# A change to a kernel

A Trainium2 kernel in raw Bass. Each change is traced through the code before it is run; then its result is given, and at the end why.

## The inputs

From the reference program:

~~~python
kernel_name = 'mk_seq_postln_d2_jaxref_r8_0048f4'
~~~

The reference program's inputs, by name, type and shape:

~~~text
L0_attn_x: float32 [2, 1024, 128]
L0_attn_w_q: float32 [128, 1024]
L0_attn_w_kv: float32 [128, 2048]
L0_attn_w_out: float32 [1024, 128]
L0_attn_b_out: float32 [128]
L0_attn_scale: float32 [1, 16, 1, 1]
L0_ffn_gate_w: float32 [8, 128]
L0_ffn_wg: float32 [8, 512, 128]
L0_ffn_wu: float32 [8, 512, 128]
L0_ffn_wd: float32 [8, 128, 512]
L1_attn_a_log: float32 [128, 16]
L1_attn_b: float32 [128, 16]
L1_attn_c: float32 [128, 16]
L1_attn_dt_w: float32 [128, 128]
L1_attn_dt_b: float32 [128]
L1_attn_conv_w: float32 [128, 1, 3]
L1_attn_conv_b: float32 [128]
L1_ffn_router_w: float32 [8, 128]
L1_ffn_w_fc: float32 [8, 512, 128]
L1_ffn_w_proj: float32 [8, 128, 512]
L1_ffn_shared_fc: float32 [512, 128]
L1_ffn_shared_proj: float32 [128, 512]
~~~

## The kernel

This version passes the check below. Parts that the changes do not touch are left out, as marked.

~~~python
import concourse.bass as bass
from concourse import mybir
from contextlib import ExitStack
F32 = mybir.dt.float32
F16 = mybir.dt.float16
BF16 = mybir.dt.bfloat16
U32 = mybir.dt.uint32
ALU = mybir.AluOpType
ACT = mybir.ActivationFunctionType
AX = mybir.AxisListType.X
P = 128
B, S, D = 2, 1024, 128
# ... lines 13 to 19 left out
DS = 16
# ... lines 21 to 23 left out
def wait(eng, sem, count):
    if not isinstance(count, int) or count > 0:
        eng.wait_ge(sem, count)
# ... lines 27 to 53 left out
def before(place, s, n=PJ):
# ... lines 55 to 75 left out
class Constants:
    def __init__(self, nc, t, io, sb, sem):
        self.t, self.io = t, io
        self.al, self.ab, self.na, self.en, self.ln, self.mxa, self.bb, self.cc = (
            sb("c_" + n, [P, DS], F32) for n in ("al", "ab", "na", "en", "ln", "mxa", "bb", "cc"))
        self.int_iota = sb("int_iota", [P, TILES], mybir.dt.int32)
        self.s_loaded, self.s_down, self.s_zero, self.s_cleared, self.s_made, self.s_sum, self.s_exp = (
            sem(n) for n in ("c_loaded", "c_down", "c_zero", "c_cleared", "c_made", "c_sum", "c_exp"))
    def sync(self, eng):
        t, io = self.t, self.io
        loads = ((self.al[:, :], "a_log"), (self.bb[:, :], "b"), (self.cc[:, :], "c"), (t["dtw"][:, :], "dtwT"),
                 (t["dtb"][:, :], "dt_b"), (t["cvw"][:, :], "conv_w"), (t["cvb"][:, :], "conv_b"),
# ... lines 88 to 92 left out
        for b in range(B):
            eng.dma_start(t["xs"][b].rearrange("(j p) c -> p j c", p=P),
                          t["zero"][:, :].unsqueeze(1).to_broadcast([P, TILES, 2 * D])).then_inc(self.s_cleared, 16)
# ... lines 96 to 100 left out
    def gpsimd(self, eng):
        t = self.t
        eng.iota(self.int_iota[:, :], pattern=[[1, TILES]], base=0, channel_multiplier=0).then_inc(self.s_made, 1)
        eng.memset(t["ones16"][:, :], 1.0).then_inc(self.s_made, 1)
        eng.memset(t["ones"][:, :], 1.0).then_inc(self.s_made, 1)
        eng.memset(t["mask"][:, :, :], 0.0).then_inc(self.s_made, 1)
        eng.wait_ge(self.s_made, 4)
        eng.tensor_copy(t["iota"][:, :], self.int_iota[:, :]).then_inc(self.s_made, 1)
        eng.affine_select(out=t["tri16"][:, :], in_=t["ones16"][:, :], compare_op=ALU.is_gt, fill=0.0, base=0,
                          pattern=[[1, P]], channel_multiplier=-1).then_inc(self.s_made, 1)
        eng.wait_ge(self.s_made, 5)
        eng.tensor_scalar(t["starts"][:, :], t["iota"][:, 0:E], float(P), None, ALU.mult).then_inc(self.s_made, 1)
    def vector(self, eng):
# ... lines 114 to 120 stand in the diff
        eng.tensor_tensor(self.ab[:, :], self.al[:, :], self.na[:, :], ALU.min).then_inc(s_sum, 1)
# ... lines 122 to 129 stand in the diff
        eng.wait_ge(self.s_exp, 1)
        eng.activation(self.ln[:, :], self.en[:, :], ACT.Ln, bias=1.0).then_inc(self.s_exp, 1)
def attention(nc, io, t):
    es = ExitStack()
    sem = Semaphores(nc, "at")
    def sb(name, shape, dt):
        return es.enter_context(nc.sbuf_tensor(name, shape, dt))
    def ps(name, shape, dt):
        return es.enter_context(nc.psum_tensor(name, shape, dt))
    with es:
        w_hi = sb("w_hi", [P, H * QKV], F16)
# ... lines 141 to 216 left out
        def heads(eng, emit, constants=None):
# ... lines 218 to 241 left out
        def _(eng):
            for c in range(WCH):
                eng.dma_start(w_f32[:, chunk(c)], io["wqkv"][:, chunk(c)]).then_inc(s_w_loaded[c], 16)
                if c == 0:
# ... lines 246 to 248 left out
                    eng.dma_start(scl[:, :], io["scale"].partition_broadcast(P)).then_inc(s_loaded["scl"], 16)
# ... lines 250 to 384 left out
        def _(eng):
# ... lines 386 to 411 left out
            def exps(i, s):
# ... lines 413 to 417 left out
                eng.activation(Pr[:, n % PB, :, :], SC[s % 2][:, :, :], ACT.Exp,
                               bias=cur_nesc[:, b:b + 1],
                               scale=cur_esc[:, b:b + 1]).then_inc(s_exps, 1)
            def slot(i, s):
# ... lines 422 to 430 left out
                if s in UP_HIGH_AT and not ended(i):
                    high_up(i, UP_HIGH_AT.index(s))
# ... lines 433 to 461 left out
        def _(eng):
            def square_sums(h, hb, g):
                G, b = 4 * h + g, g % 2
                wait(eng, s_squares, 8 * h + 2 * g + 2)
                eng.tensor_reduce(ss[:, b, :, :], sq[:, b, :, :, :], AX, ALU.add).then_inc(s_square_sums, 1)
# ... lines 467 to 469 left out
            def normalize(h, hb, g):
# ... lines 471 to 476 left out
                eng.tensor_tensor(nrm[:, b, :, :, :], qk, rn[:, b, :, :].unsqueeze(3).to_broadcast([P, 4, 2, DH]),
                                  ALU.mult).then_inc(s_normalized, 1)
# ... lines 479 to 504 left out
            def start_residual():
                eng.wait_ge(s_loaded["x"], 32)
                eng.tensor_tensor(t["x"][:, :, :], t["x"][:, :, :],
                                  bout[:, :].unsqueeze(1).to_broadcast([P, NT, D]), ALU.add).then_inc(s_residual, 1)
            def read_out(i, s):
# ... lines 510 to 515 left out
                eng.tensor_reduce(osum[:, u % 2, :, :], parts, AX, ALU.add).then_inc(s_av_read, 1)
            def add_out(i, u):
                wait(eng, s_out_product, 8 * i + u + 1)
                acc = t["x"][:, 2 * u:2 * u + 2, :]
                eng.tensor_tensor(acc, acc, out_bank(i, u).rearrange("p (r c) -> p r c", r=2),
                                  ALU.add).then_inc(s_out_added, 1)
            def head_scale(b, h):
                wait(eng, s_exps, SLOTS * (h - 1))
                eng.tensor_copy(cur_esc[:, b:b + 1], esc[:, bass.ds(h, 1)]).then_inc(s_head_scale, 1)
                eng.tensor_scalar(cur_nesc[:, b:b + 1], esc[:, bass.ds(h, 1)], -1.0, None, ALU.mult).then_inc(
# ... lines 526 to 535 left out
            def slot(i, s):
# ... lines 537 to 553 left out
                if s in UP_LOW_AT and not ended(i):
                    low_up(i, UP_LOW_AT.index(s))
# ... lines 556 to 583 left out
        def _(eng):
            def divide(i, s):
# ... lines 586 to 589 left out
                eng.tensor_tensor(Ob[:, 2 * u:2 * u + 2, DH * b:DH * b + DH], osum[:, u % 2, :, :],
                                  rden[:, u % 4, :].unsqueeze(2).to_broadcast([P, 2, DH]), ALU.mult).then_inc(
# ... lines 592 to 644 left out
TB = NT // B
TILES = 23
SORTED = TILES * P
LAG2 = 2
CHUNK = 6
CHUNKS = 4
HR = 3
YR = 8
NEA = 4
DT_MIN = 0.001
DT_RANGE = 0.1 - 0.001
SHARED_0 = 2 * TILES
SPARSE_2 = SHARED_0 + TB
# ... lines 658 to 663 stand in the diff
            return phase, u - first
    return None
def sorted_before(u):
    return sum(sorted_tile(v) is not None for v in range(u))
def shared_tile(u):
    for b, first in enumerate((SHARED_0, SHARED_1)):
        if first <= u < first + TB:
            return b, u - first
# ... lines 672 to 677 stand in the diff
    es = ExitStack()
    sem = Semaphores(nc, "mx")
    with es:
        def sb(name, shape, dt):
            return es.enter_context(nc.sbuf_tensor(name, shape, dt))
        x, xs, ys = t["x"], t["xs"], t["ys"]
        xT = sb("xT", [P, T], F32)
        xl = sb("xl", [P, T], F16)
        w1h = sb("w1h", [P, (E + 1) * FF], F16)
        w1l = sb("w1l", [P, (E + 1) * FF], F16)
        wd1 = sb("wd1", [P, (E + 1) * FF], F32)
# ... lines 689 to 691 left out
        xg = sb("xg", [P, TILES, 2 * D], F16)
# ... lines 693 to 697 left out
        scratch = sb("scratch", [P, 3 + NEA, S], F32)
        xf, sg, us = scratch[:, 0, :], scratch[:, 1, :], scratch[:, 2, :]
        ea = scratch[:, 3:3 + NEA, :]
        stage = scratch[:, :, :].rearrange("p a s -> p (a s)")[:, 0:(E + 1) * FF]
        st = sb("st", [P, HR, S], F32)
        diag = sb("diag", [P, DS, P], F32)
# ... lines 704 to 718 left out
        past = sb("past", [1, TILES, E], F32)
        owner = sb("owner", [1, TILES], F32)
        at_w = sb("at_w", [1, B, TILES], mybir.dt.int32)
        AB = [es.enter_context(nc.psum_tensor(f"AB{i}", [P, 512], F32)) for i in range(2)]
        UB = [es.enter_context(nc.psum_tensor(f"UB{i}", [P, 512], F32)) for i in range(2)]
        YB = [es.enter_context(nc.psum_tensor(f"YB{i}", [P, 512], F32)) for i in range(2)]
# ... lines 725 to 728 left out
        (s_stats, s_mv, s_ve, s_rstd, s_nmr, s_rows, s_turned, s_xT, s_xl, s_state_added) = (
            sem(n) for n in ("stats", "mv", "ve", "rstd", "nmr", "rows", "turned", "xT", "xl", "state_added"))
# ... lines 731 to 737 left out
        s_split_high, s_split_low = sem("split_high"), sem("split_low")
        s_scattered = [sem(f"scattered{i}") for i in range(4)]
        s_gathered = [[sem(f"gathered{i}_{h}") for h in range(2)] for i in range(4)]
        s_sorted_loaded = [sem(f"sorted_loaded{c}") for c in range(CHUNKS)]
        s_y_stored = [sem(f"y_stored{r}") for r in range(YR)]
        (s_sorted_turned, s_sorted_read, s_gate_products, s_up_products, s_activated, s_hidden, s_squared,
         s_down_products, s_down_read, s_shared_added, s_combined, s_out) = (
            sem(n) for n in ("sorted_turned", "sorted_read", "gate_products", "up_products", "activated", "hidden",
                             "squared", "down_products", "down_read", "shared_added", "combined", "out"))
        (s_convolved, s_step_products, s_sigmoids, s_step_inputs, s_decays, s_states, s_state_products) = (
            sem(n) for n in ("convolved", "step_products", "sigmoids", "step_inputs", "decays", "states",
# ... lines 749 to 755 stand in the diff
        def _(eng):
            def load(ph, c):
                J = TILES * ph
                js = chunk_tiles(c)
                eng.wait_ge(s_scattered[ph], 16 * 2 * TB)
                wait(eng, s_sorted_turned, J - TILES + js.stop)
                rows = xs[ph % 2].rearrange("(j p) c -> p j c", p=P)
                eng.dma_start(xg[:, js, :], rows[:, js, :]).then_inc(s_sorted_loaded[c], 16)
            def store(ph, j):
                J = TILES * ph + j
# ... lines 766 to 772 stand in the diff
                    at = TB * b + 4 * h
                    eng.dma_start(rows[:, 4 * h:4 * h + 4, :], x[:, at:at + 4, :]).then_inc(s_out, 16)
            eng.dma_start(stage, io["up1"]).then_inc(s_w1_loaded, 16)
            eng.dma_start(wd1[:, :], io["wd1"]).then_inc(s_wd1_loaded, 16)
            for c in range(CHUNKS):
                load(0, c)
            for j in range(TILES):
                store(0, j)
                if j in (14, 17, 20):
                    load(1, (j - 14) // 3)
            load(1, 3)
            for j in range(TILES):
                store(1, j)
            for c in range(CHUNKS):
                load(2, c)
            for j in range(TILES):
                store(2, j)
            for c in range(CHUNKS):
                load(3, c)
            for j in range(TILES):
                store(3, j)
            for b in range(B):
                store_out(b)
            eng.wait_ge(s_out, 16 * 2 * B)
# ... lines 797 to 820 stand in the diff
                mm.then_inc(s_logits, 1)
            def ranks(ph):
                eng.wait_ge(s_mask, ph + 1)
                b = ph % 2
                mask = t["mask"][:, b, :]
                at = route_bank(ph)[:, TB * E:TB * E + (TB + 1) * E]
                n = (TB + 1) * E
                eng.matmul(at, t["tri16"][:, :], mask, start=True, stop=False, skip_group_check=True)
                for k in range(1, TB + 1):
                    mm = eng.matmul(at[:, E * k:n], t["ones16"][:, :], mask[:, 0:n - E * k], start=False, stop=k == TB,
                                    skip_group_check=True)
                mm.then_inc(s_ranks, 1)
            def sorted_turn(u):
                ph, j = sorted_tile(u)
                J = TILES * ph + j
# ... lines 836 to 856 left out
            def up_products(u):
                if sorted_tile(u):
                    load_offsets(u)
                    l, first = sorted_tile(u)[0] // 2, weight_at[u]
                    eng.wait_ge(s_sorted_read, sorted_before(u) + 1)
                    xh, xlo = xgT[:, u % HR, 0, :], xgT[:, u % HR, 1, :]
                else:
                    b, k = shared_tile(u)
                    l, first = 1, E * FF
                    eng.wait_ge(s_xl, 2 * b + 2)
                    cols = slice(S * b + P * k, S * b + P * k + P)
# ... lines 868 to 874 stand in the diff
                    o = AB[u % 2][:, P * c:P * c + P]
                    at = bass.ds((2 - l) * first + P * c, P)
                    eng.matmul(o, wh[:, at], xh, start=True, stop=False)
                    eng.matmul(o, wh[:, at], xlo, start=False, stop=False)
                    mm = eng.matmul(o, wl[:, at], xh, start=False, stop=True)
                mm.then_inc(s_gate_products, 1)
                if l == 0:
                    wait(eng, s_hidden, u - 1)
                    for c in range(NC):
                        o = UB[u % 2][:, P * c:P * c + P]
# ... lines 885 to 889 left out
            def down_products(u):
# ... lines 891 to 895 left out
                    eng.wait_ge(s_hidden, u + 1)
                else:
                    wait(eng, s_squared, u + 1 - 2 * TILES)
                if u == SHARED_0:
                    eng.wait_ge(s_wd1_loaded, 16)
                wait(eng, s_down_read, sorted_before(u))
                wait(eng, s_shared_added, shared_before(u))
                for c in range(NC):
                    mm = eng.matmul(DB[:, 0:D], hid[:, u % HR, P * c:P * c + P],
                                    wd[l][:, bass.ds(first + P * c, P)], start=c == 0, stop=c == NC - 1)
# ... lines 906 to 919 stand in the diff
                for k in range(TB):
                    mm = eng.matmul(YB[k // 4][:, P * (k % 4):P * (k % 4) + P], st[:, N % HR, P * k:P * k + P],
                                    diag[:, n, :], start=n == 0 and k % 4 == 0, stop=n == DS - 1 and k % 4 == 3,
                                    skip_group_check=True)
                mm.then_inc(s_state_products, 1)
            turn(0, 0)
            logits(0)
            turn(0, 1)
            logits(1)
            ranks(0)
            ranks(1)
            sorted_turn(0)
            for u in range(SHARED_0 + LAG2):
                if u + 1 < SHARED_0:
                    sorted_turn(u + 1)
                if u < SHARED_0:
# ... lines 936 to 954 stand in the diff
                if u < UNITS:
# ... lines 956 to 981 stand in the diff
                    eng.activation(xT[:, at:at + 512], turn_bank(l, b, h)[:, :], ACT.Copy).then_inc(s_xT, 1)
            def split_high(ph):
                l, b = ph // 2, ph % 2
                eng.wait_ge(s_rows, TB * (4 * l + b) + TB)
                eng.activation(split[:, b, :, 0:D], x[:, TB * b:TB * b + TB, :], ACT.Copy).then_inc(s_split_high, 1)
            def weights(ph):
                b = ph % 2
                eng.wait_ge(s_differences, ph + 1)
                eng.activation(ex[:, b, :], df[:, b, :], ACT.Exp).then_inc(s_exp, 1)
            def w1_high(e):
                eng.wait_ge(s_w1_loaded, 16)
                eng.activation(w1h[:, FF * e:FF * e + FF], stage[:, FF * e:FF * e + FF], ACT.Copy).then_inc(s_w1_high, 1)
            def sorted_read(u):
                J = sorted_before(u)
                eng.wait_ge(s_sorted_turned, J + 1)
                wait(eng, s_gate_products, u - 2)
                wait(eng, s_up_products, min(u - 2, 2 * TILES))
                eng.activation(xgT[:, u % HR, :, :].rearrange("p m s -> p (m s)"), XB[:, :].bitcast(F16)[:, 0:2 * P],
                               ACT.Copy).then_inc(s_sorted_read, 1)
            def activate(u):
                eng.wait_ge(s_gate_products, u + 1)
                if u < 2 * TILES:
                    wait(eng, s_hidden, u - 1)
                    eng.activation(act[:, u % 2, :], AB[u % 2][:, :], ACT.Silu).then_inc(s_activated, 1)
                    return
                eng.activation(act[:, u % 2, :], AB[u % 2][:, :], ACT.Relu).then_inc(s_activated, 1)
                eng.wait_ge(s_activated, u + 1)
                wait(eng, s_down_products, u - HR + 1)
                eng.activation(hid[:, u % HR, :], act[:, u % 2, :], ACT.Square).then_inc(s_squared, 1)
            def down_read(u):
                J = sorted_before(u)
                eng.wait_ge(s_down_products, u + 1)
                wait(eng, s_y_stored[J % YR], 16 * (J // YR))
                eng.activation(yb[:, J % YR, :], DB[:, 0:D], ACT.Copy).then_inc(s_down_read, 1)
            def sigmoids(b):
# ... lines 1017 to 1024 stand in the diff
                wait(eng, s_states, N - NEA + 1)
                eng.activation(ea[:, N % NEA, :], sg, ACT.Exp, bias=t["A_least"][:, n:n + 1],
                               scale=t["A_step"][:, n:n + 1]).then_inc(s_decays, 1)
            rows(0, 0)
            read(0, 0)
            split_high(0)
            rows(0, 1)
            read(0, 1)
            split_high(1)
            weights(0)
            weights(1)
            sorted_read(0)
            for u in range(SHARED_0 + LAG2):
                if u + 1 < SHARED_0:
                    sorted_read(u + 1)
                if u < SHARED_0:
                    activate(u)
                if u >= LAG2:
# ... lines 1043 to 1065 stand in the diff
                if u < UNITS:
# ... lines 1067 to 1082 stand in the diff
            rows(3, 1)
# ... lines 1084 to 1090 stand in the diff
                        if l in (1, 3):
                            eng.wait_ge(s_combined, 2 * TB * (l - 1 + b) + TB * h + 4 + k % 4 + 1)
                        if l == 2:
                            eng.wait_ge(s_state_added, 2 * b + h + 1)
                        eng.bn_stats(stats[:, b, k, :], x[:, TB * b + k, :]).then_inc(s_stats, 1)
                    for k in ks:
                        eng.wait_ge(s_stats, TB * n + k + 1)
                        eng.bn_aggr(mv[:, b, k, :], stats[:, b, k, :]).then_inc(s_mv, 1)
                    eng.wait_ge(s_mv, TB * n + 4 * h + 4)
# ... lines 1100 to 1106 stand in the diff
                    eng.scalar_tensor_tensor(out=nmr[:, b, hs], in0=mv[:, b, hs, 0], scalar=-1.0, in1=rstd[:, b, hs],
                                             op0=ALU.mult, op1=ALU.mult).then_inc(s_nmr, 1)
            def split_low(ph):
                b = ph % 2
                eng.wait_ge(s_split_high, ph + 1)
                eng.tensor_tensor(split[:, b, :, D:2 * D], x[:, TB * b:TB * b + TB, :], split[:, b, :, 0:D],
                                  ALU.subtract).then_inc(s_split_low, 1)
            def choose(ph):
                b = ph % 2
                lg = route_bank(ph)[:, 0:TB * E].rearrange("p (k e) -> p k e", e=E)
                eng.wait_ge(s_logits, ph + 1)
# ... lines 1118 to 1132 left out
                eng.tensor_tensor(t["mask"][:, b, 0:TB * E].rearrange("p (k e) -> p k e", e=E), hot[:, 0, :, :],
                                  hot[:, 1, :, :], ALU.add).then_inc(s_mask, 1)
            def probabilities(ph):
                b = ph % 2
                eng.wait_ge(s_exp, ph + 1)
                eng.tensor_scalar(e1[:, b, :], ex[:, b, :], 1.0, None, ALU.add).then_inc(s_denominator, 1)
# ... lines 1139 to 1141 left out
                eng.tensor_tensor(pk[:, b, 1, :], ex[:, b, :], pk[:, b, 0, :], ALU.mult).then_inc(s_second_weight, 1)
            def place(ph):
# ... lines 1144 to 1151 left out
                eng.tensor_reduce(tiles[:, :], over[:, :, :], AX, ALU.add).then_inc(s_tile_counts, 1)
                eng.wait_ge(s_tile_counts, ph + 1)
                eng.tensor_tensor_scan(cum[:, :], t["ones"][:, :], tiles[:, :], 0.0, ALU.mult,
                                       ALU.add).then_inc(s_tile_ends, 1)
# ... lines 1156 to 1158 left out
                eng.scalar_tensor_tensor(out=pos[:, :, :], in0=base[:, :].unsqueeze(1).to_broadcast([P, TB, E]),
                                         scalar=float(P), in1=rank, op0=ALU.mult, op1=ALU.add).then_inc(s_positions, 1)
                eng.wait_ge(s_positions, ph + 1)
                eng.tensor_tensor(prod[:, :, :, :], hot[:, :, :, :],
                                  pos[:, :, :].unsqueeze(1).to_broadcast([P, 2, TB, E]), ALU.mult).then_inc(
                                      s_products, 1)
                eng.wait_ge(s_products, ph + 1)
                eng.tensor_reduce(slot_values[:, :, :], prod[:, :, :, :], AX, ALU.add).then_inc(s_slot_values, 1)
                eng.wait_ge(s_slot_values, ph + 1)
                eng.tensor_copy(slots[:, b, :, :], slot_values[:, :, :]).then_inc(s_slots, 1)
                eng.tensor_tensor(past[:, :, :], cum[0:1, :].unsqueeze(1).to_broadcast([1, TILES, E]),
                                  t["iota"][0:1, 0:TILES].unsqueeze(2).to_broadcast([1, TILES, E]),
                                  ALU.is_le).then_inc(s_past, 1)
                eng.wait_ge(s_past, ph + 1)
                eng.tensor_reduce(owner[:, :], past[:, :, :], AX, ALU.add).then_inc(s_owners, 1)
                eng.wait_ge(s_owners, ph + 1)
                eng.tensor_scalar(at_w[:, b, :], owner[:, :], float(E - 1), float(FF), ALU.min,
                                  ALU.mult).then_inc(s_weight_offsets, 1)
# ... lines 1177 to 1180 left out
            def diagonal(n):
                eng.tensor_scalar(diag[:, n, :], t["ident32"][:, :], t["bc"][:, n:n + 1], None, ALU.mult).then_inc(
                    s_diag, 1)
            def hidden(u):
                eng.wait_ge(s_activated, u + 1)
                eng.wait_ge(s_up_products, u + 1)
                wait(eng, s_down_products, u - HR + 1)
                eng.tensor_tensor(hid[:, u % HR, :], act[:, u % 2, :], UB[u % 2][:, :], ALU.mult).then_inc(s_hidden, 1)
            def add_shared(u):
                b, k = shared_tile(u)
                eng.wait_ge(s_down_products, u + 1)
                xk = x[:, TB * b + k, :]
                eng.tensor_tensor(xk, xk, DB[:, 0:D], ALU.add).then_inc(s_shared_added, 1)
            def combine(ph, h):
                b = ph % 2
                eng.wait_ge(s_gathered[ph][h], 16 * TB)
                if ph > 1:
                    eng.wait_ge(s_shared_added, TB * b + TB)
                for k in range(2):
                    for i in range(4 * h, 4 * h + 4):
                        if k:
                            eng.wait_ge(s_combined, 2 * TB * ph + TB * h + i % 4 + 1)
                        xi = x[:, TB * b + i, :]
                        eng.scalar_tensor_tensor(out=xi, in0=yg[:, k, i, :], scalar=pk[:, b, k, i:i + 1], in1=xi,
                                                 op0=ALU.mult, op1=ALU.add).then_inc(s_combined, 1)
            def finish(ph):
                for h in range(2):
                    combine(ph, h)
                    statistics(ph // 2 * 2 + 1, ph % 2, (h,))
            def add_states(b):
                wait(eng, s_state_products, DS * b + DS)
                for h in range(2):
                    at = TB * b + 4 * h
                    eng.tensor_tensor(x[:, at:at + 4, :], x[:, at:at + 4, :],
                                      YB[h][:, :].rearrange("p (r c) -> p r c", r=4), ALU.add).then_inc(
# ... lines 1216 to 1227 stand in the diff
                eng.scalar_tensor_tensor(out=xf[:, 1:S], in0=xs[:, 0:S - 1], scalar=t["cvw"][:, 0:1], in1=xf[:, 1:S],
                                         op0=ALU.mult, op1=ALU.add).then_inc(s_convolved, 1)
                eng.wait_ge(s_convolved, 3 * b + 2)
                eng.scalar_tensor_tensor(out=xf[:, 0:S - 1], in0=xs[:, 1:S], scalar=t["cvw"][:, 2:3],
                                         in1=xf[:, 0:S - 1], op0=ALU.mult, op1=ALU.add).then_inc(s_convolved, 1)
            def step_inputs(b):
# ... lines 1234 to 1240 stand in the diff
                eng.wait_ge(s_step_inputs, b + 1)
                eng.wait_ge(s_decays, N + 1)
                wait(eng, s_state_products, N - HR + 1)
                eng.tensor_tensor_scan(st[:, N % HR, :], ea[:, N % NEA, :], us, 0.0, ALU.mult, ALU.add).then_inc(
                    s_states, 1)
            statistics(0, 0)
            statistics(0, 1)
            shifts(0, 0)
            shifts(0, 1)
            choose(0)
            split_low(0)
            probabilities(0)
            place(0)
            choose(1)
            split_low(1)
            probabilities(1)
            place(1)
            for u in range(SHARED_0):
                hidden(u)
                if u < E + 1:
                    w1_low(u)
# ... lines 1262 to 1296 stand in the diff
            choose(3)
            split_low(3)
            probabilities(3)
            place(3)
            low(1)
            for u in range(TB):
                add_shared(SHARED_1 + u)
            finish(2)
            shifts(3, 0)
            finish(3)
            shifts(3, 1)
# ... lines 1308 to 1314 stand in the diff
                    eng.tensor_tensor(rstd[:, b, hs], ve[:, b, hs], t["half"][:, 0:1].to_broadcast([P, 4]),
                                      ALU.pow).then_inc(s_rstd, 1)
            def scatter(ph, first=None):
                b = ph % 2
                eng.wait_ge(s_slots, ph + 1)
                eng.wait_ge(s_split_low, ph + 1)
                for k in range(2):
                    for i in range(TB):
                        if first is not None:
                            wait(eng, s_gate_products, first + TB * k + i)
                        eng.indirect_dma_start(
                            out=xs[b], out_offset=bass.IndirectOffsetOnAxis(ap=slots[:, b, k, i:i + 1], axis=0),
                            in_=split[:, b, i, :], in_offset=None).then_inc(s_scattered[ph], 16)
            def gather(ph, first=None):
                b = ph % 2
                for r in range(YR):
                    wait(eng, s_y_stored[r], 16 * len(range(r, TILES * ph + TILES, YR)))
                wait(eng, s_combined, 2 * TB * ph)
                for m in range(2 * TB):
                    h, k, i = m // TB, m % TB // 4, m // TB * 4 + m % 4
                    if first is not None:
                        wait(eng, s_gate_products, first + m)
                    eng.indirect_dma_start(
                        out=yg[:, k, i, :], out_offset=None, in_=ys[b],
                        in_offset=bass.IndirectOffsetOnAxis(ap=slots[:, b, k, i:i + 1], axis=0)).then_inc(
                            s_gathered[ph][h], 16)
            inverse_deviations(0, 0)
# ... lines 1342 to 1355 stand in the diff
            inverse_deviations(3, 1)
    sem.end()
def program(nc, io, out):
    ctx = ExitStack()
    with ctx:
        def sb(name, shape, dt):
            return ctx.enter_context(nc.sbuf_tensor(name, shape, dt))
        t = {
            "x": sb("x", [P, NT, D], F32),
            "ident16": sb("ident16", [P, P], F16),
            "ident32": sb("ident32", [P, P], F32),
            "tri16": sb("tri16", [P, P], F16),
            "ones16": sb("ones16", [P, P], F16),
            "zero": sb("zero", [P, 2 * D], F16),
            "mask": sb("mask", [P, B, (TB + 1) * E], F16),
            "half": sb("half", [P, 1], F32),
            "ones": sb("ones", [P, E], F32),
            "iota": sb("iota", [P, TILES], F32),
            "starts": sb("starts", [P, E], F32),
            "w0h": sb("w0h", [P, E * 2 * FF], F16),
            "w0l": sb("w0l", [P, E * 2 * FF], F16),
            "wd0": sb("wd0", [P, E * FF], F32),
            "gate": sb("gate", [P, E], F32),
# ... lines 1379 to 1384 stand in the diff
            "A_least": sb("A_least", [P, DS], F32),
            "bc": sb("bc", [P, DS], F32),
            "xs": [nc.dram_tensor(f"xs{b}", (SORTED, 2 * D), F16).ap() for b in range(B)],
            "ys": [nc.dram_tensor(f"ys{b}", (SORTED, D), F32).ap() for b in range(B)],
        }
        attention(nc, io, t)
        mixtures(nc, io, t, out)
def layout(inputs):
    import numpy as np
    a = {k: np.asarray(v) for k, v in inputs.items()}
    x = a["L0_attn_x"].reshape(T, D)
# ... lines 1396 to 1403 left out
    named = {
# ... lines 1405 to 1409 left out
        "scale": a["L0_attn_scale"].reshape(H),
# ... lines 1411 to 1436 left out
~~~

## The check

Each version is built for the chip and then run in the instruction-level simulator with its race detector on. The run must end, and the outputs must be finite and agree with the reference within bounds. A version can fail by a data race, a semaphore race, a deadlock, NaN or inf, wrong values, a read of memory that it has not written, or a refusal by the build. The simulator fills memory that was never written with NaN and refuses most reads of bytes that still belong to an earlier tile.

## Change 1, to the kernel above

~~~diff
--- before.py
+++ after.py
@@ -114,7 +114,7 @@
         t, s_sum = self.t, self.s_sum
         eng.wait_ge(self.s_loaded, 16 * 9)
         eng.tensor_scalar(self.na[:, :], self.al[:, :], -1.0, None, ALU.mult).then_inc(s_sum, 1)
-        eng.scalar_tensor_tensor(out=t["bc"][:, :], in0=self.bb[:, :], scalar=DT_RANGE, in1=self.cc[:, :], op0=ALU.mult,
+        eng.scalar_tensor_tensor(out=t["bc"][:, :], in0=self.bb[:, :], scalar=DT_RANGE / 2, in1=self.cc[:, :], op0=ALU.mult,
                                  op1=ALU.mult).then_inc(s_sum, 1)
         eng.tensor_scalar(self.mxa[:, :], self.al[:, :], 0.0, None, ALU.max).then_inc(s_sum, 1)
         eng.wait_ge(s_sum, 3)
@@ -122,8 +122,9 @@
         eng.wait_ge(self.s_exp, 2)
         eng.tensor_tensor(self.na[:, :], self.mxa[:, :], self.ln[:, :], ALU.add).then_inc(s_sum, 1)
         eng.wait_ge(s_sum, 5)
-        eng.tensor_scalar(t["A_step"][:, :], self.na[:, :], -DT_RANGE, None, ALU.mult).then_inc(s_sum, 1)
-        eng.tensor_scalar(t["A_least"][:, :], self.na[:, :], -DT_MIN, None, ALU.mult).then_inc(s_sum, 1)
+        eng.tensor_scalar(t["A_step"][:, :], self.na[:, :], -DT_RANGE / 2, None, ALU.mult).then_inc(s_sum, 1)
+        eng.tensor_scalar(t["A_least"][:, :], self.na[:, :], -DT_MIN - DT_RANGE / 2, None, ALU.mult).then_inc(s_sum, 1)
+        eng.tensor_scalar(t["dtb_half"][:, :], t["dtb"][:, :], 0.5, None, ALU.mult).then_inc(s_sum, 1)
     def scalar(self, eng):
         eng.wait_ge(self.s_sum, 4)
         eng.activation(self.en[:, :], self.ab[:, :], ACT.Exp).then_inc(self.s_exp, 1)
@@ -658,6 +659,14 @@
 SHARED_1 = SPARSE_2 + TILES
 SPARSE_3 = SHARED_1 + TB
 UNITS = SPARSE_3 + TILES
+TURN_1 = SHARED_0 - 1
+STEP_1 = SHARED_0 + 4
+TURN_2 = SPARSE_2 + 8
+def states_behind(u):
+    if u == SPARSE_2 - 1:
+        return range(6)
+    k = u - SPARSE_2
+    return range(6 + 2 * k, 8 + 2 * k) if 0 <= k < 5 else ()
 def sorted_tile(u):
     for phase, first in enumerate((0, TILES, SPARSE_2, SPARSE_3)):
         if first <= u < first + TILES:
@@ -672,6 +681,9 @@
     return None
 def shared_before(u):
     return sum(shared_tile(v) is not None for v in range(u))
+NORMS = ((0, 0), (0, 1), (1, 0), (2, 0), (1, 1), (2, 1), (3, 0), (3, 1))
+def norm_number(l, b):
+    return NORMS.index((l, b))
 def chunk_tiles(c):
     return slice(CHUNK * c, min(CHUNK * c + CHUNK, TILES))
 def mixtures(nc, io, t, out):
@@ -749,7 +761,7 @@
                              "state_products"))
         block = es.enter_context(nc.Block())
         def turn_bank(l, b, h):
-            return (AB if (l, b) == (1, 1) else UB if l == 2 else YB)[h]
+            return (UB if l == 2 else YB)[h]
         def route_bank(ph):
             return (DB, XB, UB[0], UB[0])[ph]
         @block.sync
@@ -766,7 +778,7 @@
                 eng.wait_ge(s_down_read, J + 1)
                 eng.dma_start(ys[ph % 2][P * j:P * j + P, :], yb[:, J % YR, :]).then_inc(s_y_stored[J % YR], 16)
             def store_out(b):
-                n = 6 + b
+                n = norm_number(3, b)
                 rows = out[b].rearrange("(t p) d -> p t d", p=P)
                 for h in range(2):
                     eng.wait_ge(s_rows, TB * n + 4 * h + 4)
@@ -797,24 +809,24 @@
         @block.tensor
         def _(eng):
             def turn(l, b):
-                n = 2 * l + b
+                n = norm_number(l, b)
                 for h in range(2):
                     eng.wait_ge(s_rows, TB * n + 4 * h + 4)
                     if (l, b) == (1, 1):
-                        eng.wait_ge(s_activated, 2 * TILES)
+                        eng.wait_ge(s_state_added, h + 1)
                     elif l == 2:
                         eng.wait_ge(s_hidden, 2 * TILES)
                         eng.wait_ge(s_positions, b + 2)
                         eng.wait_ge(s_over, b + 2)
                     elif n:
-                        wait(eng, s_xT, 2 * (n - 1) + h + 1)
+                        eng.wait_ge(s_xT, 2 * (n - 1) + h + 1)
                     for r in range(4):
                         mm = eng.transpose(turn_bank(l, b, h)[:, P * r:P * r + P], x[:, TB * b + 4 * h + r, :],
                                            t["ident32"][:, :])
                     mm.then_inc(s_turned, 1)
             def logits(ph):
                 l, b = ph // 2, ph % 2
-                eng.wait_ge(s_xT, 2 * (4 * l + b) + 2)
+                eng.wait_ge(s_xT, 2 * norm_number(2 * l, b) + 2)
                 for k in range(TB):
                     mm = eng.matmul(route_bank(ph)[:, E * k:E * k + E], xT[:, b * S + P * k:b * S + P * k + P],
                                     t[("gate", "router")[l]][:, :], start=True, stop=True)
@@ -868,7 +880,6 @@
                     xh, xlo = high(xT[:, cols])[:, 1::2], xl[:, cols]
                 wait(eng, s_activated, u - 1)
                 if u == SHARED_0:
-                    eng.wait_ge(s_sigmoids, 4)
                     eng.wait_ge(s_w1_low, E + 1)
                 wh, wl = up[l]
                 for c in range(NC):
@@ -906,14 +917,14 @@
                 mm.then_inc(s_down_products, 1)
             def step_products(b):
                 eng.wait_ge(s_convolved, 3 * b + 3)
-                eng.wait_ge(s_xT, 2 * (2 + b) + 2)
+                eng.wait_ge(s_xT, 2 * norm_number(1, b) + 2)
                 for h in range(2):
                     eng.matmul(turn_bank(1, b, h)[:, :], t["dtw"][:, :], xf[:, 512 * h:512 * h + 512], start=True,
                                stop=True).then_inc(s_step_products, 1)
             def state_products(b, n):
                 N = DS * b + n
                 if n == 0:
-                    eng.wait_ge(s_sigmoids, 2)
+                    eng.wait_ge(s_sigmoids, 2 * b + 2)
                     wait(eng, s_state_added, 2 * b)
                     eng.wait_ge(s_diag, DS)
                 eng.wait_ge(s_states, N + 1)
@@ -936,19 +947,16 @@
                     up_products(u)
                 if u >= LAG2:
                     down_products(u - LAG2)
-            turn(1, 0)
-            step_products(0)
+                if u == TURN_1:
+                    turn(1, 0)
+                if u == TURN_1 + 1:
+                    step_products(0)
             for n in range(DS):
                 state_products(0, n)
-                if n == 8:
-                    turn(1, 1)
-                if n == 13:
-                    step_products(1)
             turn(2, 0)
             logits(2)
             ranks(2)
-            state_products(1, 0)
-            state_products(1, 1)
+            turn(1, 1)
             for u in range(SHARED_0, UNITS + LAG2):
                 if u + 1 < UNITS and sorted_tile(u + 1):
                     sorted_turn(u + 1)
@@ -956,26 +964,26 @@
                     up_products(u)
                 if u >= SHARED_0 + LAG2:
                     down_products(u - LAG2)
-                if SHARED_0 <= u < SHARED_0 + 7:
-                    state_products(1, 2 + u - SHARED_0)
-                if u in (56, 57, 59, 60, 62, 63, 65):
-                    state_products(1, 9 + (56, 57, 59, 60, 62, 63, 65).index(u))
-                if u == 69:
+                if u == STEP_1:
+                    step_products(1)
+                for n in states_behind(u):
+                    state_products(1, n)
+                if u == TURN_2:
                     turn(2, 1)
                     logits(3)
-                if u == 73:
+                if u == TURN_2 + 2:
                     ranks(3)
         @block.scalar
         def _(eng):
             def rows(l, b):
-                n = 2 * l + b
+                n = norm_number(l, b)
                 for k in range(TB):
                     eng.wait_ge(s_nmr, 2 * n + k // 4 + 1)
                     xk = x[:, TB * b + k, :]
                     eng.activation(xk, xk, ACT.Identity, bias=nmr[:, b, k:k + 1], scale=rstd[:, b, k:k + 1]).then_inc(
                         s_rows, 1)
             def read(l, b):
-                n = 2 * l + b
+                n = norm_number(l, b)
                 for h in range(2):
                     eng.wait_ge(s_turned, 2 * n + h + 1)
                     at = b * S + 512 * h
@@ -1017,8 +1025,8 @@
                 wait(eng, s_decays, DS * b)
                 for h in range(2):
                     eng.wait_ge(s_step_products, 2 * b + h + 1)
-                    eng.activation(sg[:, 512 * h:512 * h + 512], turn_bank(1, b, h)[:, :], ACT.Sigmoid,
-                                   bias=t["dtb"][:, 0:1]).then_inc(s_sigmoids, 1)
+                    eng.activation(sg[:, 512 * h:512 * h + 512], turn_bank(1, b, h)[:, :], ACT.Tanh,
+                                   bias=t["dtb_half"][:, 0:1], scale=0.5).then_inc(s_sigmoids, 1)
             def decays(b, n):
                 N = DS * b + n
                 eng.wait_ge(s_sigmoids, 2 * b + 2)
@@ -1043,23 +1051,19 @@
                     down_read(u - LAG2)
                 if u < E + 1:
                     w1_high(u)
-            rows(1, 0)
-            read(1, 0)
+                if u == TURN_1:
+                    rows(1, 0)
+                if u == TURN_1 + 1:
+                    read(1, 0)
             sigmoids(0)
             for n in range(DS):
                 decays(0, n)
-                if n == 12:
-                    rows(1, 1)
-                    read(1, 1)
-            sigmoids(1)
-            decays(1, 0)
-            decays(1, 1)
             rows(2, 0)
             read(2, 0)
             split_high(2)
             weights(2)
-            decays(1, 2)
-            decays(1, 3)
+            rows(1, 1)
+            read(1, 1)
             for u in range(SHARED_0, UNITS + LAG2):
                 if u + 1 < UNITS and sorted_tile(u + 1):
                     sorted_read(u + 1)
@@ -1067,16 +1071,20 @@
                     activate(u)
                 if u >= SHARED_0 + LAG2 and sorted_tile(u - LAG2):
                     down_read(u - LAG2)
-                if SHARED_0 <= u < SHARED_0 + 7:
-                    decays(1, 4 + u - SHARED_0)
-                if u in (55, 57, 58, 60, 61):
-                    decays(1, 11 + (55, 57, 58, 60, 61).index(u))
-                if u == 68:
+                if u == STEP_1:
+                    sigmoids(1)
+                    for n in range(NEA):
+                        decays(1, n)
+                if STEP_1 < u < SPARSE_2:
+                    decays(1, NEA + u - STEP_1 - 1)
+                for n in states_behind(u):
+                    if NEA + 3 <= n + 5 < DS:
+                        decays(1, n + 5)
+                if u == TURN_2:
                     rows(2, 1)
-                if u == 69:
                     read(2, 1)
                     split_high(3)
-                if u == 71:
+                if u == TURN_2 + 1:
                     weights(3)
                 if u == SPARSE_3 + 21:
                     rows(3, 0)
@@ -1084,7 +1092,7 @@
         @block.vector
         def _(eng):
             def statistics(l, b, halves=range(2)):
-                n = 2 * l + b
+                n = norm_number(l, b)
                 for h in halves:
                     ks = range(4 * h, 4 * h + 4)
                     for k in ks:
@@ -1100,7 +1108,7 @@
                     eng.tensor_scalar(ve[:, b, 4 * h:4 * h + 4], mv[:, b, 4 * h:4 * h + 4, 1], EPS, None,
                                       ALU.add).then_inc(s_ve, 1)
             def shifts(l, b, halves=range(2)):
-                n = 2 * l + b
+                n = norm_number(l, b)
                 for h in halves:
                     hs = slice(4 * h, 4 * h + 4)
                     eng.wait_ge(s_rstd, 2 * n + h + 1)
@@ -1216,12 +1224,12 @@
                                           s_state_added, 1)
             def low(b):
                 for h in range(2):
-                    eng.wait_ge(s_xT, 2 * (4 + b) + h + 1)
+                    eng.wait_ge(s_xT, 2 * norm_number(2, b) + h + 1)
                     at = slice(b * S + 512 * h, b * S + 512 * h + 512)
                     eng.tensor_tensor(xl[:, at], xT[:, at], high(xT[:, at])[:, 1::2], ALU.subtract).then_inc(s_xl, 1)
             def convolve(b):
                 xs = xT[:, b * S:b * S + S]
-                eng.wait_ge(s_xT, 2 * (2 + b) + 2)
+                eng.wait_ge(s_xT, 2 * norm_number(1, b) + 2)
                 eng.tensor_scalar(xf, xs, t["cvw"][:, 1:2], t["cvb"][:, 0:1], ALU.mult, ALU.add).then_inc(
                     s_convolved, 1)
                 eng.wait_ge(s_convolved, 3 * b + 1)
@@ -1234,7 +1242,7 @@
                 eng.wait_ge(s_sigmoids, 2 * b + 2)
                 eng.wait_ge(s_convolved, 3 * b + 3)
                 wait(eng, s_states, DS * b)
-                eng.scalar_tensor_tensor(out=us, in0=sg, scalar=DT_MIN / DT_RANGE, in1=xf, op0=ALU.add,
+                eng.scalar_tensor_tensor(out=us, in0=sg, scalar=1.0 + 2.0 * DT_MIN / DT_RANGE, in1=xf, op0=ALU.add,
                                          op1=ALU.mult).then_inc(s_step_inputs, 1)
             def scan(b, n):
                 N = DS * b + n
@@ -1262,35 +1270,35 @@
                 elif u < E + 1 + DS // 2:
                     diagonal(2 * (u - E - 1))
                     diagonal(2 * (u - E - 1) + 1)
-                if u == 44:
-                    finish(0)
-            shifts(1, 0)
+                if u == 33:
+                    combine(0, 0)
+                if u == 41:
+                    combine(0, 1)
+                    statistics(1, 0)
+                if u == 43:
+                    shifts(1, 0)
             convolve(0)
             step_inputs(0)
             for n in range(DS):
                 scan(0, n)
-                if n == 9:
-                    finish(1)
-                    shifts(1, 1)
-                if n == 12:
-                    convolve(1)
             add_states(0)
             statistics(2, 0)
-            step_inputs(1)
+            finish(1)
             shifts(2, 0)
-            scan(1, 0)
             choose(2)
             split_low(2)
             probabilities(2)
             place(2)
+            shifts(1, 1)
             low(0)
-            scan(1, 1)
-            for u in range(TB + LAG2):
-                scan(1, 2 + u)
-                if u >= LAG2:
-                    add_shared(SHARED_0 + u - LAG2)
-            for n in range(2 + TB + LAG2, DS):
+            convolve(1)
+            for k in range(4):
+                add_shared(SHARED_0 + k)
+            step_inputs(1)
+            for n in range(DS):
                 scan(1, n)
+                if n < 4:
+                    add_shared(SHARED_0 + 4 + n)
             add_states(1)
             statistics(2, 1)
             shifts(2, 1)
@@ -1308,7 +1316,7 @@
         @block.gpsimd
         def _(eng):
             def inverse_deviations(l, b):
-                n = 2 * l + b
+                n = norm_number(l, b)
                 for h in range(2):
                     hs = slice(4 * h, 4 * h + 4)
                     eng.wait_ge(s_ve, 2 * n + h + 1)
@@ -1342,14 +1350,14 @@
             inverse_deviations(0, 1)
             scatter(0)
             scatter(1, -3)
-            gather(0, 27)
+            gather(0, 25)
             inverse_deviations(1, 0)
             gather(1)
+            inverse_deviations(2, 0)
             inverse_deviations(1, 1)
-            inverse_deviations(2, 0)
             scatter(2)
             inverse_deviations(2, 1)
-            scatter(3, 69)
+            scatter(3, 66)
             gather(2, SPARSE_3 + 1)
             inverse_deviations(3, 0)
             gather(3)
@@ -1379,6 +1387,7 @@
             "router": sb("router", [P, E], F32),
             "dtw": sb("dtw", [P, D], F32),
             "dtb": sb("dtb", [P, 1], F32),
+            "dtb_half": sb("dtb_half", [P, 1], F32),
             "cvw": sb("cvw", [P, 3], F32),
             "cvb": sb("cvb", [P, 1], F32),
             "A_step": sb("A_step", [P, DS], F32),
~~~

### Trace

1. The diff, hunk by hunk.
 - Constants.vector: `bc` scaled by `DT_RANGE / 2`, `A_step` and `A_least` re-based, new `dtb_half` written, one more `s_sum` increment.
 - Globals: `TURN_1` = 45, `STEP_1` = 50, `TURN_2` = 62, `states_behind`. `SHARED_0` = 46, `SPARSE_2` = 54, `SHARED_1` = 77, `SPARSE_3` = 85, `UNITS` = 108.
 - `NORMS` and `norm_number`: (0,0)=0, (0,1)=1, (1,0)=2, (2,0)=3, (1,1)=4, (2,1)=5, (3,0)=6, (3,1)=7.
 - `turn_bank(1,1)` moves from AB to YB; `store_out`, `turn`, `logits`, `step_products`, `rows`, `read`, `statistics`, `shifts`, `low`, `convolve`, `inverse_deviations` take the new number.
 - `up_products` loses the `s_sigmoids` 4 wait; `state_products` waits for `2 * b + 2`.
 - Tensor, scalar, vector and gpsimd program orders are rearranged; `sigmoids` uses Tanh; `step_inputs` has a new constant; `dtb_half` [P,1] F32 is allocated.

2. Is the arithmetic still the same function? The sigmoid is 0.5 + 0.5·tanh(z/2). The new activation has scale 0.5 and bias 0.5·dtb, so it yields tanh(z/2). The step is DT_MIN + R/2 + (R/2)·tanh. `A_step` = -R/2·na and `A_least` = (-DT_MIN - R/2)·na give that exponent. `us` is tanh + 1 + 2·DT_MIN/R times `xf`, and `bc` carries R/2, giving the same product. The values agree.

3. Is `dtb_half` written before its read, and are `s_sum` counts kept? The increments run na 1, bc 2, mxa 3, ab 4, na 5, then A_step, A_least, dtb_half. The printed waits stop at 5 and all lie before the new increment. Its input `dtb` is among the loads covered by `wait_ge(self.s_loaded, 16 * 9)`. It is written beside `A_step` in the constants code and read in the later `mixtures` block. The operands are SBUF [P,1] fp32, legal on the vector engine.

4. Do the engines issue the norms in the `NORMS` order? Vector: statistics (0,0), (0,1), (1,0) at u=41, (2,0), (1,1) inside `finish(1)`, (2,1). Shifts: (1,0) at u=43, (2,0), (1,1), (2,1). Gpsimd: inv (1,0), (2,0), (1,1), (2,1). Scalar rows: (1,0), (2,0), (1,1), (2,1). Tensor turns: the same. So every counter rises in the new order; what remains is that every wait on those counters uses the new numbers.

5. The first changed stretch, u = 33 to 47. `gather(0, 25)` asks for `s_gate_products` 25+m, up to 32 for half 0 and 40 for half 1. `combine(0, 0)` stands after `hidden(33)`, which needed 34 gate products, and `combine(0, 1)` after `hidden(41)`, which needed 42. Statistics for (1,0) wait for `s_combined` 5..8 and 13..16, which are met. Inv(1,0) follows gather(0) on gpsimd, and `shifts(1, 0)` at u=43 gets its rstd.
 At u=45 scalar runs activate(45), down_read(43), then `rows(1, 0)` waiting for `s_nmr` 5 and 6. Tensor at u=45 has done up_products(45) and down_products(43) before `turn(1, 0)` waits for `s_rows` 20 and 24, so no cycle there.

6. u=46. Tensor: down_products(44), then `step_products(0)` waiting for `s_convolved` 3 and `s_xT` 6. Scalar: down_read(44), then `read(1, 0)` waiting for `s_turned` 5 and 6, already given. Vector leaves its loop after hidden(45) and `convolve(0)` waits for `s_xT` 6. Step products overwrite YB only after that read. Then u=47 gives down_products(45) and down_read(45). This closes.

7. Mixer 0. `sigmoids(0)` reads YB, `state_products(0, 0)` waits for `s_sigmoids` 2 before writing YB. Scans and decays run with the printed HR and NEA waits. `add_states(0)` waits for `s_state_products` 16, then `statistics(2, 0)` waits for `s_state_added` 1 and 2 and raises `s_ve` to 8. `finish(1)` needs gather(1), whose y tiles come from down_read(45), done. It raises `s_ve` to 10. Inv(2,0) follows gather(1), raising `s_rstd` to 8, so `shifts(2, 0)` raises `s_nmr` to 8.

8. Scalar after `decays(0, 15)`: `rows(2, 0)`, `read(2, 0)`, `split_high(2)`, `weights(2)`, `rows(1, 1)`, `read(1, 1)`. `rows(2, 0)` has n=3, waits for `s_nmr` 7 and 8, and raises `s_rows` from 24 to 32. Tensor `turn(2, 0)` needs 28 and 32, and `read(2, 0)` needs `s_turned` 7 and 8; both come.

9. `split_high(2)`: is its wait renumbered? The printed body is `l, b = ph // 2, ph % 2` and `eng.wait_ge(s_rows, TB * (4 * l + b) + TB)`, and no hunk touches it. With ph=2, l=1, b=0 and TB=8 it asks for 40. In the old order (2,0) was norm 4, and rows through (2,0) gave exactly 5·8 = 40. In the new order rows (0,0), (0,1), (1,0), (2,0) give 4·8 = 32.

10. Can any other instruction raise `s_rows` to 40? The only increments shown are in `rows`, all on the scalar queue. The next one is `rows(1, 1)`, which stands after `split_high(2)` and `weights(2)` in the same stream. The Trainium skill's architecture page gives each engine its own instruction stream with its own program counter, and its PSUM page calls the ScalarE queue strict FIFO, so `rows(1, 1)` cannot overtake the stalled wait. Scalar stops at 32 for ever.

11. What hangs with it? Vector can finish `choose(2)` from `logits(2)`, then `split_low(2)` waits for `s_split_high` 3, which never comes. Gpsimd `scatter(2)` waits for `s_slots` 3 and `s_split_low` 3. Tensor may do `ranks(2)`, then `turn(1, 1)` waits for `s_rows` 36. Sync waits for `s_scattered[2]`. Every engine is stuck.

12. Other places. `split_high(3)` asks for 8·5+8 = 48, and norm 5 gives 48, so that one matches. `turn(1, 1)` into YB waits for `s_state_added` h+1, so the vector read of YB is over. AB no longer holds a turn, so the removed `s_sigmoids` 4 wait protected nothing else there. `states_behind` covers 0..5 at u=53 and 6..15 at u=54..58. Decays on scalar are 0..3 at 50, 4..6 at 51..53, 7..10 from n+5 for n = 2..5 at u=53, then 11..15 for n up to 10; all sixteen appear once in order. None of these is reached.

13. Weighing. Before the stall, the traced new accesses are ordered by printed waits, and no early race was found. The stale count in `split_high` is independent of timing: the scalar engine waits for an increment that stands later in its own stream. The forecast is a deadlock at `split_high(2)`.

Verdict before the run: it deadlocks (chance of passing: 2 in 100).

### Result

The version deadlocked.

~~~text
DeadlockException: Deadlock detected!
simulate(): machine quiescent with 29 timeline(s) still parked — deadlock:
  core 0 I-15780: parked on SemWait { wait: SyncWait { sync_type: semaphore, id: 142, ant_name: Some("scattered2_mx"), wait_mode: sem_ge_imm, wait_value: Some(256), wait_reg: None }, receive_overhead_ns: 0 }
  core 0 I-21888: parked on SemWait { wait: SyncWait { sync_type: semaphore, id: 110, ant_name: Some("rows_mx"), wait_mode: sem_ge_imm, wait_value: Some(36), wait_reg: None }, receive_overhead_ns: 12 }
  core 0 I-26359: parked on SemWait { wait: SyncWait { sync_type: semaphore, id: 110, ant_name: Some("rows_mx"), wait_mode: sem_ge_imm, wait_value: Some(40), wait_reg: None }, receive_overhead_ns: 8 }
[cut]
~~~

## Trying a fix

Steps 9 and 10 found it: I-26359 is parked at `rows_mx` 40, `split_high(2)`'s stale count, while I-21888 wants 36 and I-15780 `scattered2_mx` 256. Its repair uses `norm_number`. The second edit mends a hidden cycle: `add_shared(52)` precedes `scan(1, 3)`, which u=53 needs before `down_products(52)`.

~~~diff
--- before.py
+++ after.py
@@ -991,5 +991,5 @@
             def split_high(ph):
                 l, b = ph // 2, ph % 2
-                eng.wait_ge(s_rows, TB * (4 * l + b) + TB)
+                eng.wait_ge(s_rows, TB * norm_number(2 * l, b) + TB)
                 eng.activation(split[:, b, :, 0:D], x[:, TB * b:TB * b + TB, :], ACT.Copy).then_inc(s_split_high, 1)
             def weights(ph):
@@ -1298,6 +1298,6 @@
             for n in range(DS):
                 scan(1, n)
-                if n < 4:
-                    add_shared(SHARED_0 + 4 + n)
+                if n in (0, 1, 6, 7):
+                    add_shared(SHARED_0 + 4 + (0, 1, 6, 7).index(n))
             add_states(1)
             statistics(2, 1)
~~~

`split_high` now asks for 8, 16, 32 and 48, all raised before it. Scans 0 to 5 no longer stand behind `down_products(52)`, and scans 6 and 7 precede `down_products(53)` only where u=54 needs them. Additions keep their order and counts, so DB waits still match. The risk is a race or stale count in left-out lines, in code that the first stall kept from running. A pass is more likely than not. Chance of passing: 77 in 100.

The patched version passed the check.

The patched version passes; it was not run on a chip. Both hunks passed together, so no run shows the `add_shared` hunk to be needed; the printed order does. "Scans 0 to 5 no longer stand behind" is false for 0 to 2, which already preceded `add_shared(52)`. The patch cures both waits and keeps `states_behind`; the last two early additions come later, after scans 6 and 7. Splitting `range(6)` was another place.

## Why change 1 failed

A wait for at least a count can be met only if enough increments lie outside the waiting stream's own future. `split_high` is not in the diff and kept the old numbering, in which `rows(1, 1)` ran before `rows(2, 0)`; that order made its count right before the change. The rule comes from the code's counts plus the Trainium skill's account of engines running their own instruction streams. A chip would hang too, since the wait can never be met (not run).

A second cycle lay behind it; no run shows it alone. At u = 53 `state_products(1, 3)` needs `scan(1, 3)`, which followed `add_shared(52)`. That needs `down_products(52)`, which the tensor engine issues at u = 54. The rule is that no item which one engine awaits may stand, in the other's queue, behind work that needs a later item of the first. Spread `add_shared` calls at n = 0, 1, 6, 7 keep to it: scans 0 to 5 precede `add_shared(52)`, and scans 6 and 7 precede `add_shared(53)`.

The trace in hindsight. The forecast was right, and steps 9 and 10 decided it. Step 11's count for `turn(1, 1)` and the semaphore that it names for the sync wait match the message. Step 12 is incomplete: of the second mixer's schedule it checked only which products fall at which u and that the decays "appear once in order". It did not follow tensor's products 0..5 at u=53 against the vector order `scan(1, 2)`, `add_shared(52)`, `scan(1, 3)`, so it missed the second cycle, which the first run did not reach. Step 3 rested partly on the left-out rest of the load list.

To carry over. When a change reorders the producers of a cumulative semaphore, recompute every wait on it, including functions that the diff leaves alone. When work is batched inside a loop, check each batch against what the other engine's queue holds between its items.
